# A change to a kernel

A Trainium2 kernel in raw Bass. Each change is traced through the code before it is run; then its result is given, and at the end why.

## The inputs

From the reference program:

~~~python
kernel_name = 'mk_cond_seq_d4_seqx_r8_1734e7'
~~~

The reference program's inputs, by name, type and shape:

~~~text
x: float32 [64, 32, 256]
itok_B_17_1546: int32 [64]
itok_B_1_2: int32 [64]
_lenS: int32 [64]
L0_cond_Wq: float32 [256, 256]
L0_cond_Wk: float32 [256, 256]
L0_cond_Wv: float32 [256, 256]
L0_cond_Wp: float32 [256, 256]
L0_cond_bp: float32 [256]
L0_cond_cW1: float32 [256, 1024]
L0_cond_cb1: float32 [1024]
L0_cond_cW2: float32 [1024, 256]
L0_cond_cb2: float32 [256]
L0_cond_mW1: float32 [512, 1024]
L0_cond_mb1: float32 [1024]
L0_cond_mW2: float32 [1024, 256]
L0_cond_mb2: float32 [256]
L1_cond_W_down: float32 [3, 256, 128]
L1_cond_b_down: float32 [3, 128]
L1_cond_W_up: float32 [3, 128, 256]
L1_cond_b_up: float32 [3, 256]
L1_cond_gamma: float32 [3, 256]
L1_cond_beta: float32 [3, 256]
L2_cond_W_down: float32 [3, 256, 128]
L2_cond_b_down: float32 [3, 128]
L2_cond_W_up: float32 [3, 128, 256]
L2_cond_b_up: float32 [3, 256]
L2_cond_ln_w: float32 [3, 256]
L2_cond_ln_b: float32 [3, 256]
L3_cond_W_down: float32 [3, 256, 128]
L3_cond_b_down: float32 [3, 128]
L3_cond_W_up: float32 [3, 128, 256]
L3_cond_b_up: float32 [3, 256]
L3_cond_ln_w: float32 [3, 256]
L3_cond_ln_b: float32 [3, 256]
~~~

## The kernel

This version passes the check below. Parts that the changes do not touch are left out, as marked.

~~~python
from contextlib import ExitStack
import concourse.bass as bass
from concourse import mybir
F32 = mybir.dt.float32
F32R = mybir.dt.float32r
I32 = mybir.dt.int32
ALU = mybir.AluOpType
ACT = mybir.ActivationFunctionType
AX = mybir.AxisListType
P = 128
B, T, V = 64, 32, 256
H = 4 * V
KD = 128
ROLES, LAYERS = 3, 3
VB = V // P
HB = H // P
Q = P // T
GT = 4
GR = GT * P
GB = GT * Q
NG = B // GB
AHEAD = 2
GROUPS = ((0, GR), (GR, GR), (2 * GR, GR), (3 * GR, GR // 2), (3 * GR + GR // 2, GR // 2))
NM = len(GROUPS)
WIN = P // T
NW = B // WIN
MIXED = (4, 5)
MIXED_AT = MIXED[0] * WIN
MIXED_BATCHES = len(MIXED) * WIN
WAVES = {1: (0, 1, 2, 3), 2: (4, 5, 6, 7), 3: (8, 9, 10, 11), 4: (12, 13)}
LAST = (14, 15)
SLOTS = 4
SPOTS = 14
ROLE_COLS = NW - len(MIXED) + MIXED_BATCHES
EPS = 1e-5
CW1, CW2, MW1, MW2 = 0, 2 * H, 4 * H, 8 * H
CHUNK = 1024
NCHUNK = 10
STAGES = 6
EARLY = 3
AW = 2 * V + 1
def build(nc, x, codes, roles, Wq, Wk, Wv, Wp, bp, cW1, cb1, cW2, cb2, mW1, mb1, mW2, mb2, adapters, out):
    x_rows = x.rearrange("b t v -> (b t) v")
    out_rows = out.rearrange("b t v -> (b t) v")
    with ExitStack() as ctx:
        def sb(name, shape, dt=F32, scope=ctx):
            return scope.enter_context(nc.sbuf_tensor(name, shape, dt))
        def sem(name):
            return ctx.enter_context(nc.semaphore(name))
        bank = [ctx.enter_context(nc.psum_tensor(f"bank{i}", [P, GR], F32)) for i in range(8)]
        ident = sb("ident", [P, P])
        feature_id = sb("feature_id", [P, VB])
        row_in_batch = sb("row_in_batch", [P, 1])
        row_idx = sb("row_idx", [P, NW], I32)
        role_table = sb("role_table", [1, ROLE_COLS], I32)
        cms_bias = sb("cms_bias", [P, VB, B])
        bias = sb("bias", [P, 22])
        minus_half = sb("minus_half", [P, 1])
        CB1, MB1, BP, CB2, MB2 = 0, 8, 16, 18, 20
        packed_w = nc.dram_tensor("packed_w", (P, ROLES * LAYERS, AW), F32).ap()
        packed_rows = nc.dram_tensor("packed_rows", (ROLES, LAYERS, 2, V), F32).ap()
        xT = sb("xT", [P, VB, NG * GR])
        at_hi = sb("at_hi", [P, 2, VB, GR], F32R)
        at_lo = sb("at_lo", [P, 2, VB, GR], F32R)
        class Attention:
            def __init__(self, n, banks, scope):
                self.yz = sb(f"yz{n}", [P, VB, GR], scope=scope)
                self.xr = sb(f"xr{n}", [P, GT, V], scope=scope)
                self.pd = sb(f"pd{n}", [P, GT, P], scope=scope)
                self.row_max = sb(f"row_max{n}", [P, GT], scope=scope)
                self.shifted = sb(f"shifted{n}", [P, GT, T], scope=scope)
                self.expd = sb(f"expd{n}", [P, GT, T], scope=scope)
                self.row_sum = sb(f"row_sum{n}", [P, 2, GT], scope=scope)
                self.banks = [bank[b] for b in banks]
        with ExitStack() as scope:
            first_attention = Attention(0, (4, 5), scope)
            fold = sb("fold", [P, 2, VB, V], scope=scope)
        mixed_w = [sb(f"mixed_w{w}", [P, 2, AW]) for w in MIXED]
        sb("unused", [P, 1792])
        with ExitStack() as scope:
            roles_i = sb("roles_i", [B, B + 1], I32, scope=scope)
            code_col_i = sb("code_col_i", [B, 1], I32, scope=scope)
            ones = sb("ones", [B, P], scope=scope)
            batch_id = sb("batch_id", [B, B], scope=scope)
            own_id = sb("own_id", [P, P], scope=scope)
            role_id = sb("role_id", [B, ROLES], scope=scope)
            earlier = sb("earlier", [B, B], scope=scope)
            bias_rows = sb("bias_rows", [22, P], scope=scope)
            acol_rows = sb("acol_rows", [21, P], scope=scope)
            acol = sb("acol", [P, 21], scope=scope)
            dbias = sb("dbias", [P, LAYERS * ROLES], scope=scope)
            brow = sb("brow", [ROLES * (LAYERS - 1), 2, V], scope=scope)
            rk = sb("rk", [B, 2, B + 1], scope=scope)
            same = sb("same", [B, ROLES + 1, B], scope=scope)
            counts = sb("counts", [B, ROLES + 1], scope=scope)
            counts_i = sb("counts_i", [B, ROLES], I32, scope=scope)
            left_i = sb("left_i", [B, ROLES], I32, scope=scope)
            masks = sb("masks", [B, 3, ROLES], scope=scope)
            parts = sb("parts", [B, 4, ROLES], scope=scope)
            sums = sb("sums", [B, 4], scope=scope)
            rs = sb("rs", [B, 8], scope=scope)
            onehot = sb("onehot", [B, B], scope=scope)
            code_rep = sb("code_rep", [B, P], scope=scope)
            code_col = sb("code_col", [B, 1], scope=scope)
            prep_w = sb("prep_w", [P, (LAYERS - 1) * ROLES, V], scope=scope)
            second_attention = Attention(1, (6, 7), scope)
            stage = sb("stage", [P, STAGES, CHUNK], scope=scope)
            raw = sb("raw", [P, 4, VB, V], scope=scope)
            wT = sb("wT", [P, 3, VB, V], scope=scope)
        class Slot:
            def __init__(self, n):
                self.w = sb(f"adapter_w{n}", [P, 2, AW])
                self.rows = sb(f"adapter_rows{n}", [P, 2, V])
                self.up_bias = sb(f"up_bias{n}", [P, V])
                self.x = sb(f"window_x{n}", [P, V])
                self.y = sb(f"window_y{n}", [P, V])
                self.stats = sb(f"stats{n}", [P, 6])
                self.moments = sb(f"moments{n}", [P, 2])
                self.var = sb(f"var_eps{n}", [P, 1])
                self.rstd = sb(f"rstd{n}", [P, 1])
                self.w_in = [sem(f"adapter_w_in{n}_{k}") for k in range(2)]
                self.rows_in = sem(f"adapter_rows_in{n}")
                self.stats_step = sem(f"stats_step{n}")
                self.var_ready = sem(f"var_ready{n}")
                self.rstd_ready = sem(f"rstd_ready{n}")
                self.centred = sem(f"centred{n}")
                self.x_ready = sem(f"window_x_ready{n}")
                self.stored = sem(f"stored{n}")
# ... lines 129 to 143 left out
            def __init__(self, n, sum_bank, turn_bank):
                self.w = sb(f"last_w{n}", [P, LAYERS, AW])
                self.rows = sb(f"last_rows{n}", [P, LAYERS, 2, V])
                self.up_bias = sb(f"last_up_bias{n}", [P, V])
                self.xT = sb(f"last_xT{n}", [P, VB, P])
                self.h = sb(f"last_h{n}", [P, P])
                self.x = sb(f"last_x{n}", [P, V])
                self.y = sb(f"last_y{n}", [P, V])
                self.stats = sb(f"last_stats{n}", [P, 6])
                self.moments = sb(f"last_moments{n}", [P, 2])
                self.var = sb(f"last_var_eps{n}", [P, 1])
                self.rstd = sb(f"last_rstd{n}", [P, 1])
                self.sum_bank, self.turn_bank = sum_bank, turn_bank
                self.loaded = sem(f"last_loaded{n}")
                self.turned = sem(f"last_turned{n}")
                self.xT_ready = sem(f"last_xT_ready{n}")
                self.down_done = sem(f"last_down_done{n}")
                self.h_ready = sem(f"last_h_ready{n}")
                self.up_done = sem(f"last_up_done{n}")
                self.stats_step = sem(f"last_stats_step{n}")
                self.var_ready = sem(f"last_var_ready{n}")
                self.rstd_ready = sem(f"last_rstd_ready{n}")
                self.centred = sem(f"last_centred{n}")
                self.x_ready = sem(f"last_x_ready{n}")
                self.stored = sem(f"last_stored{n}")
        last = [Last(n, bank[n], bank[(4, 6)[n]]) for n in range(len(LAST))]
        def attention(g):
            return second_attention if g == 1 else first_attention
        def high(cols):
            return c_hi[:, cols] if cols.stop <= MW1 else m_hi[:, cols.start - MW1:cols.stop - MW1]
        def low(cols):
            return c_lo[:, cols] if cols.stop <= MW1 else m_lo[:, cols.start - MW1:cols.stop - MW1]
        roles_in = sem("roles_in")
        code_in = sem("code_in")
        bias_in = sem("bias_in")
        raw_in = [sem(f"raw_in{n}") for n in range(4)]
        adapter_in = sem("adapter_in")
        rows_packed = sem("rows_packed")
        weights_packed = sem("weights_packed")
        id_consts = sem("id_consts")
        earlier_ready = sem("earlier_ready")
        more_consts = sem("more_consts")
        ident_ready = sem("ident_ready")
        row_ids = sem("row_ids")
        consts_zero = sem("consts_zero")
        route_step = sem("route_step")
        onehot_ready = sem("onehot_ready")
        code_ready = sem("code_ready")
        rows_turned = sem("rows_turned")
        sorted_ready = sem("sorted_ready")
        tables_ready = sem("tables_ready")
        half_ready = sem("half_ready")
        rows_known = sem("rows_known")
        roles_known = sem("roles_known")
        bias_turned = sem("bias_turned")
        bias_ready = sem("bias_ready")
        acol_turned = sem("acol_turned")
        acol_ready = sem("acol_ready")
        down_bias_done = sem("down_bias_done")
        down_bias_ready = sem("down_bias_ready")
        brow_summed = sem("brow_summed")
        wT_turned = sem("wT_turned")
        wT_copied = sem("wT_copied")
        folded = sem("folded")
        fold_ready = sem("fold_ready")
        chunk_hi = sem("chunk_hi")
        chunk_lo = sem("chunk_lo")
        x_in = [sem(f"x_in{g}") for g in range(NG)]
        xT_turned = sem("xT_turned")
        xT_ready = sem("xT_ready")
        y_done = sem("y_done")
        y_ready = sem("y_ready")
        scores_done = sem("scores_done")
        softmax_step = sem("softmax_step")
        shifted_ready = sem("shifted_ready")
        exp_ready = sem("exp_ready")
        pd_clear = sem("pd_clear")
        pd_ready = sem("pd_ready")
        z_done = sem("z_done")
        z_ready = sem("z_ready")
        at_done = sem("at_done")
        at_hi_ready = sem("at_hi_ready")
        at_lo_ready = sem("at_lo_ready")
        hidden_done = sem("hidden_done")
        gelu_done = sem("gelu_done")
        h_hi_ready = sem("h_hi_ready")
        h_lo_ready = sem("h_lo_ready")
        h_used = sem("h_used")
        cms_copied = sem("cms_copied")
        cms_hi_ready = sem("cms_hi_ready")
        cms_lo_ready = sem("cms_lo_ready")
        base_ready = sem("base_ready")
        mod_summed = sem("mod_summed")
        x1_ready = sem("x1_ready")
        filled = {b: sem(f"filled{b}") for b in (4, 5, 6, 7)}
        emptied = {b: sem(f"emptied{b}") for b in (4, 5, 6, 7)}
        mixed_in = [sem(f"mixed_in{w}") for w in MIXED]
        stage_in = [sem(f"stage_in{s}") for s in range(STAGES)]
        block = ctx.enter_context(nc.Block())
        def mm3(pe, o, w_hi_ap, w_lo_ap, r_hi_ap, r_lo_ap, first, last):
            pe.matmul(o, w_hi_ap, r_hi_ap, start=first, stop=False)
            pe.matmul(o, w_lo_ap, r_hi_ap, start=False, stop=False)
            return pe.matmul(o, w_hi_ap, r_lo_ap, start=False, stop=last)
        def linked(engine, counter, base):
            n = [0]
            def link(ins):
                n[0] += 1
                ins.then_inc(counter, 1)
                engine.wait_ge(counter, base + n[0])
            return link
        def quarter(q):
            return slice(q * T, (q + 1) * T)
        def two(ap):
            return ap.rearrange("p (k m) -> p k m", k=2)
        PRIMED = 1
        SOFTMAX_STEPS = 4
        core = [("H", 0), ("H", 1)]
        for n in range(HB - 2):
            core += [("D", n), ("H", n + 2)]
        core += [("D", HB - 2), ("Ha", HB), ("D", HB - 1), ("C", 0), ("Ha", HB + 1), ("Hb", HB), ("Hb", HB + 1)]
        for n in range(HB, 2 * HB - 2):
            core += [("D", n), ("H", n + 2)]
        core += [("D", 2 * HB - 2), ("D", 2 * HB - 1), ("F", 0)]
        ATTENTION = {0: {("H", 10): ("X", 2), ("H", 11): ("Y", 2), ("H", 13): ("S", 2), ("H", 14): ("P", 2),
# ... lines 268 to 271 left out
        CHUNK_AT = {("H", 2): 5, ("H", 3): 6, ("H", 4): 7, ("H", 5): 8, ("H", 6): 9}
        SPOT = {step: n for n, step in enumerate(
            [("H", n) for n in range(2, HB)] + [("H", n) for n in range(HB + 2, 2 * HB)] +
            [("D", 2 * HB - 2), ("F", 0)])}
        HALF = {step: n for n, step in enumerate(
            [("D", n) for n in range(1, HB - 1)] + [("D", n) for n in range(HB + 1, 2 * HB - 2)])}
        def turns(wave, spot):
            return [(w, spot - i) for i, w in enumerate(WAVES.get(wave, ()))]
        def ups(wave, spot):
            return [(w, at // 4) for w, at in turns(wave, spot) if at % 4 == 1 and 0 <= at // 4 < LAYERS]
        def downs(wave, spot):
            return [(w, at // 4) for w, at in turns(wave, spot) if at % 4 == 0 and 0 <= at // 4 < LAYERS]
        def norms(wave, spot):
            return [(w, at // 4) for w, at in turns(wave, spot) if at % 4 == 2 and 0 <= at // 4 < LAYERS]
        def starts(wave, spot):
            return [w for w, at in turns(wave, spot) if at == 0]
        def turned(wave, spot):
            return [(w, at // 4 + 1) for w, at in turns(wave, spot) if at % 4 == 3 and 1 <= at // 4 + 1 < LAYERS]
        def bank_of(kind, w):
            return {"U": 6, "T": 7, "S": 6 if w < SLOTS else 4, "D": 7 if w < SLOTS else 5}[kind]
        use, order = {}, {}
# ... lines 293 to 304 left out
        def item(w, layer):
            return LAYERS * (w // SLOTS) + layer
        def slot_of(w):
            return slots[w % SLOTS]
        def w_loads(w, layer):
            return sum(1 for v in range(w % SLOTS, w + 1, SLOTS) if v not in MIXED for n in range(LAYERS)
                       if item(v, n) % 2 == item(w, layer) % 2 and (v < w or n <= layer))
        def row_loads(w, layer):
            return sum((WIN if v in MIXED else 1) * (2 if n == 0 else 1) for v in range(w % SLOTS, w + 1, SLOTS)
                       for n in range(LAYERS) if v < w or n <= layer)
        def batch_w(w, layer, q):
            return slot_of(w).w[:, q, :] if q < 2 else mixed_w[MIXED.index(w)][:, q - 2, :]
        def window_w(w, layer):
            return slot_of(w).w[:, item(w, layer) % 2, :]
        def w_is_in(engine, w, layer):
            if w in MIXED:
                engine.wait_ge(mixed_in[MIXED.index(w)], 16 * WIN * (layer + 1))
            else:
                engine.wait_ge(slot_of(w).w_in[item(w, layer) % 2], 16 * w_loads(w, layer))
        def x1_needed(w):
            return PRIMED + VB * next(n + 1 for n, (first, rows) in enumerate(GROUPS) if (w + 1) * P <= first + rows)
        def columns(w):
            return slice(w * P, (w + 1) * P)
        def role_col(w):
            return w if w < MIXED[0] else w - len(MIXED) + MIXED_BATCHES
        ADAPTER_DMAS = LAYERS + (LAYERS - 1) * (2 + VB + 1)
        @block.sync
        def _(sp):
            sp.dma_start(roles_i[:, 0:B], roles.partition_broadcast(B)).then_inc(roles_in, 16)
            for n, w in enumerate((Wq, Wk, Wv, Wp)):
                sp.dma_start(raw[:, n, :, :], w.rearrange("(k p) m -> p k m", p=P)).then_inc(raw_in[n], 16)
            for at, n, b in ((CB1, 8, cb1), (MB1, 8, mb1), (BP, 2, bp), (CB2, 2, cb2), (MB2, 2, mb2)):
                sp.dma_start(bias_rows[at:at + n, :], b.rearrange("(j p) -> j p", p=P)).then_inc(bias_in, 16)
            n = 0
            for w, k in ((cW1, 1), (cW2, 4), (mW1, 1), (mW2, 4)):
                rows = w.rearrange("(c k p) m -> c p k m", k=k, p=P)
                for c in range(rows.shape[0]):
                    if n == EARLY:
                        for g in range(AHEAD):
                            sp.wait_ge(x_in[g], 16 * GT)
                    if n >= STAGES:
                        sp.wait_ge(chunk_lo, n - STAGES + 1)
# ... lines 347 to 350 left out
            for layer, (wd, bd, wu, bu, gamma, beta) in enumerate(adapters):
                sp.dma_start(acol_rows[3 * layer:3 * layer + 3, :], bd).then_inc(adapter_in, 16)
                if layer > 0:
                    at = 9 + 6 * (layer - 1)
                    sp.dma_start(acol_rows[at:at + 6, :], bu.rearrange("r (k p) -> (r k) p", p=P)).then_inc(adapter_in, 16)
                    for k in range(VB):
                        sp.dma_start(prep_w[:, ROLES * (layer - 1):ROLES * layer, k * KD:(k + 1) * KD],
# ... lines 358 to 374 left out
            for layer in range(LAYERS):
                sp.dma_start(w4[:, :, layer, 2 * V:AW],
                             dbias[:, ROLES * layer:ROLES * (layer + 1)].rearrange("p (r a) -> p r a", a=1),
                             allow_slow_non_contiguous=True).then_inc(weights_packed, 16)
            sp.wait_ge(roles_known, 1)
            sp.wait_ge(at_done, AHEAD)
# ... lines 381 to 386 left out
            def role(n):
                return sp.value_load(role_table[0:1, n:n + 1], min_val=0, max_val=ROLES - 1)
            def load_w(o, which, layer, counter):
                sp.dma_start(o, packed_w[:, bass.ds(which * LAYERS + layer, 1), :].rearrange("p a m -> p (a m)"))\
                    .then_inc(counter, 16)
            def load_rows(o, which, layer, n, counter):
                sp.dma_start(o, all_rows[bass.ds(which * LAYERS + layer, 1), :].to_broadcast([n, 2 * V]))\
                    .then_inc(counter, 16)
            def load_up_bias(o, which, n, counter):
                sp.dma_start(o, adapters[0][3][bass.ds(which, 1), :].to_broadcast([n, V])).then_inc(counter, 16)
# ... lines 397 to 414 left out
            def window_rows(w, layer):
# ... lines 416 to 419 left out
                if w in MIXED:
                    for q in range(WIN):
                        load_rows(flat[quarter(q), :], roles_of[w][q], layer, T, slot.rows_in)
                        if layer == 0:
                            load_up_bias(slot.up_bias[quarter(q), :], roles_of[w][q], T, slot.rows_in)
                else:
                    load_rows(flat, roles_of[w][0], layer, P, slot.rows_in)
                    if layer == 0:
                        load_up_bias(slot.up_bias[:, :], roles_of[w][0], P, slot.rows_in)
            def last_weights():
                sp.wait_ge(h_used, PRIMED + 2 * HB * (NM - 1) + HB)
                for n, w in enumerate(LAST):
                    roles_of[w] = [role(role_col(w))]
                    sp.dma_start(last[n].w[:, :, :], packed_w[:, bass.ds(roles_of[w][0] * LAYERS, LAYERS), :])\
                        .then_inc(last[n].loaded, 16)
                    load_up_bias(last[n].up_bias[:, :], roles_of[w][0], P, last[n].loaded)
            def last_rows():
                for n, w in enumerate(LAST):
                    sp.dma_start(last[n].rows[:, :, :, :].rearrange("p l n v -> p (l n v)"),
                                 packed_rows.rearrange("r l n v -> r (l n v)")[bass.ds(roles_of[w][0], 1), :]
                                 .to_broadcast([P, LAYERS * 2 * V])).then_inc(last[n].loaded, 16)
# ... lines 441 to 451 left out
        def _(pool):
            pool.iota(batch_id[:, :], [[1, B]], base=0, channel_multiplier=0,
                      allow_small_or_imprecise_dtypes=True).then_inc(id_consts, 1)
            pool.iota(own_id[:, :], [[0, P]], base=0, channel_multiplier=1,
                      allow_small_or_imprecise_dtypes=True).then_inc(id_consts, 1)
            pool.iota(role_id[:, :], [[1, ROLES]], base=0, channel_multiplier=0,
                      allow_small_or_imprecise_dtypes=True).then_inc(id_consts, 1)
            pool.memset(ident[:, :], 0.0).then_inc(consts_zero, 1)
            pool.wait_ge(consts_zero, 1)
            pool.affine_select(out=ident[:, :], in_=ident[:, :], compare_op=ALU.not_equal, fill=1.0, base=0,
                               pattern=[[-1, P]], channel_multiplier=1).then_inc(ident_ready, 1)
            for q in range(Q):
                if q:
                    pool.wait_ge(row_ids, q)
                pool.iota(row_in_batch[quarter(q), :], [[1, 1]], base=0, channel_multiplier=1,
                          allow_small_or_imprecise_dtypes=True).then_inc(row_ids, 1)
            pool.wait_ge(row_ids, Q)
            pool.memset(ones[:, :], 1.0).then_inc(more_consts, 1)
            pool.iota(feature_id[:, :], [[P, VB]], base=0, channel_multiplier=1,
                      allow_small_or_imprecise_dtypes=True).then_inc(more_consts, 1)
            pool.memset(minus_half[:, :], -0.5).then_inc(half_ready, 1)
            pool.wait_ge(rows_known, 1)
            def gather(g):
                for t in range(GT):
                    pool.indirect_dma_start(out=attention(g).xr[:, t, :], out_offset=None, in_=x_rows,
                                            in_offset=bass.IndirectOffsetOnAxis(ap=row_idx[:, g * GT + t:g * GT + t + 1],
                                                                                axis=0)).then_inc(x_in[g], 16)
            def store(x_tile, w, counter):
                pool.indirect_dma_start(out=out_rows, out_offset=bass.IndirectOffsetOnAxis(ap=row_idx[:, w:w + 1], axis=0),
                                        in_=x_tile[:, :], in_offset=None,
                                        bounds_check=B * T - 1, oob_is_err=False).then_inc(counter, 16)
# ... lines 483 to 489 left out
            def before(wave, spot):
                for w, layer in norms(wave, spot):
                    if layer == LAYERS - 1:
                        pool.wait_ge(slot_of(w).x_ready, item(w, layer) + 1)
                        store(slot_of(w).x, w, slot_of(w).stored)
            def after(wave, spot):
                for w, layer in ups(wave, spot):
                    slot, k = slot_of(w), item(w, layer)
                    pool.wait_ge(slot.var_ready, k + 1)
                    pool.tensor_tensor(slot.rstd[:, :], slot.var[:, :], minus_half[:, :], ALU.pow)\
                        .then_inc(slot.rstd_ready, 1)
# ... lines 501 to 521 left out
        def _(act):
# ... lines 523 to 525 left out
            def turned_weights(n):
                act.wait_ge(wT_turned, n + 1)
                act.activation(wT[:, n, :, :], two(bank[n][:, :]), ACT.Copy).then_inc(wT_copied, 1)
            def folded_weights(n):
                act.wait_ge(folded, n + 1)
                act.activation(fold[:, n, :, :], two(bank[(3, 0)[n]][:, :]), ACT.Copy).then_inc(fold_ready, 1)
            def chunks(first, last_chunk):
                for c in range(first, last_chunk):
                    act.wait_ge(stage_in[c % STAGES], 16 * (c // STAGES + 1))
                    act.activation(high(slice(c * CHUNK, (c + 1) * CHUNK)), stage[:, c % STAGES, :], ACT.Copy)\
                        .then_inc(chunk_hi, 1)
            def attention_part(stage_name, g):
                a = attention(g)
                if stage_name == "X":
                    act.wait_ge(xT_turned, g + 1)
                    for vb in range(VB):
                        act.activation(xT[:, vb, bass.ts(g, GR)], a.banks[vb][:, :], ACT.Copy).then_inc(xT_ready, 1)
                if stage_name == "Y":
                    act.wait_ge(y_done, g + 1)
                    for vb in range(VB):
                        act.activation(a.yz[:, vb, :], a.banks[vb][:, :], ACT.Copy).then_inc(y_ready, 1)
                if stage_name == "S":
                    act.wait_ge(shifted_ready, g + 1)
                    act.activation(a.expd[:, :, :], a.shifted[:, :, :], ACT.Exp, scale=float(V) ** -0.5)\
                        .then_inc(exp_ready, 1)
                if stage_name == "Z":
                    act.wait_ge(z_done, g + 1)
                    for vb in range(VB):
                        act.activation(a.yz[:, vb, :], a.banks[vb][:, :], ACT.Copy).then_inc(z_ready, 1)
                if stage_name == "B":
                    act.wait_ge(at_done, g + 1)
                    for vb in range(VB):
                        act.activation(at_hi[:, g % 2, vb, :], a.banks[vb][:, :], ACT.Identity,
                                       bias=bias[:, BP + vb:BP + vb + 1]).then_inc(at_hi_ready, 1)
            def part(step, n, g):
# ... lines 561 to 574 left out
            def after(wave, spot):
                for w, layer in downs(wave, spot):
# ... lines 577 to 581 left out
                    if w in MIXED:
                        for q in range(WIN):
                            ins = act.activation(window_h[:, n % 2, quarter(q)], bank[b][:, quarter(q)], ACT.Gelu,
                                                 bias=batch_w(w, layer, q)[:, 2 * V:AW])
                    else:
# ... lines 587 to 589 left out
            def half(wave, spot):
                for w, layer in turned(wave, spot):
                    n = order["T", w, layer]
                    act.wait_ge(filled[7], use["T", w, layer] + 1)
                    if n >= 2:
                        read_by = next(t[1:] for t, m in order.items() if t[0] == "T" and m == n - 2)
                        act.wait_ge(filled[bank_of("D", read_by[0])], use["D", *read_by] + 1)
                    act.activation(window_xT[:, n % 2, :, :], two(bank[7][:, 0:V]), ACT.Copy).then_inc(emptied[7], 1)
            def last_part(stage_name, tail, layer):
                if stage_name == "turn":
                    act.wait_ge(tail.turned, layer + 1)
                    act.activation(tail.xT[:, :, :], two(tail.turn_bank[:, 0:V]), ACT.Copy).then_inc(tail.xT_ready, 1)
                if stage_name == "down":
                    act.wait_ge(tail.down_done, layer + 1)
                    act.activation(tail.h[:, :], tail.turn_bank[:, 0:P], ACT.Gelu,
                                   bias=tail.w[:, layer, 2 * V:AW]).then_inc(tail.h_ready, 1)
# ... lines 606 to 647 left out
        def _(dve):
# ... lines 649 to 685 left out
            dve.tensor_scalar(onehot[:, :], batch_id[:, :], place, None, ALU.is_equal).then_inc(onehot_ready, 1)
            dve.wait_ge(code_in, 16)
            link(dve.tensor_copy(code_col[:, :], code_col_i[:, :]))
            dve.wait_ge(more_consts, 2)
            dve.tensor_scalar(code_rep[:, :], ones[:, :], code_col[:, :], None, ALU.mult).then_inc(code_ready, 1)
            dve.wait_ge(rows_turned, 1)
            dve.wait_ge(row_ids, Q)
            dve.tensor_scalar(row_idx[:, :], bank[7][:, 0:NW], float(T), row_in_batch[:, :],
                              ALU.mult, ALU.add).then_inc(rows_known, 1)
            def sorted_tables():
                dve.wait_ge(sorted_ready, 1)
                dve.tensor_copy(role_table[:, :], bank[6][0:1, B:B + ROLE_COLS]).then_inc(roles_known, 1)
                dve.wait_ge(bias_ready, 1)
                for vb in range(VB):
                    ins = dve.tensor_scalar(cms_bias[:, vb, :], bank[6][:, 0:B], feature_id[:, vb:vb + 1],
                                            bias[:, CB2 + vb:CB2 + vb + 1], ALU.is_equal, ALU.add)
                ins.then_inc(tables_ready, 1)
            def down_biases():
                dve.wait_ge(acol_ready, 1)
                dve.tensor_copy(dbias[:, 0:ROLES], acol[:, 0:ROLES]).then_inc(down_bias_ready, 1)
                dve.wait_ge(down_bias_done, 1)
                dve.tensor_tensor(dbias[:, ROLES:ROLES * LAYERS], acol[:, ROLES:ROLES * LAYERS],
                                  bank[7][:, 0:ROLES * (LAYERS - 1)], ALU.subtract).then_inc(down_bias_ready, 1)
            def chunks(first, last_chunk):
                for c in range(first, last_chunk):
                    cols = slice(c * CHUNK, (c + 1) * CHUNK)
                    dve.wait_ge(chunk_hi, c + 1)
                    dve.tensor_tensor(low(cols), stage[:, c % STAGES, :], high(cols).bitcast(F32),
                                      ALU.subtract).then_inc(chunk_lo, 1)
            def attention_part(stage_name, g):
                a = attention(g)
                if stage_name == "S":
                    link = linked(dve, softmax_step, SOFTMAX_STEPS * g)
                    dve.wait_ge(scores_done, g + 1)
                    scores = a.banks[0][:, 0:GT * T].rearrange("p (i t) -> p i t", t=T)
                    link(dve.tensor_reduce(a.row_max[:, :], scores, AX.X, ALU.max))
                    dve.tensor_tensor(a.shifted[:, :, :], scores, a.row_max[:, :].unsqueeze(2).to_broadcast([P, GT, T]),
                                      ALU.subtract).then_inc(shifted_ready, 1)
                if stage_name == "P":
                    link = linked(dve, softmax_step, SOFTMAX_STEPS * g + 1)
                    dve.wait_ge(exp_ready, g + 1)
                    link(dve.tensor_reduce(a.row_sum[:, 0, :], a.expd[:, :, :], AX.X, ALU.add))
                    link(dve.reciprocal(a.row_sum[:, 1, :], a.row_sum[:, 0, :]))
                    link(dve.tensor_tensor(a.expd[:, :, :], a.expd[:, :, :],
                                           a.row_sum[:, 1, :].unsqueeze(2).to_broadcast([P, GT, T]), ALU.mult))
                    dve.wait_ge(pd_clear, 2)
                    for q in range(Q):
                        ins = dve.transpose(a.pd[quarter(q), :, quarter(q)], a.expd[quarter(q), :, :])
                    ins.then_inc(pd_ready, 1)
                if stage_name == "B":
                    dve.wait_ge(at_hi_ready, VB * (g + 1))
                    for vb in range(VB):
                        dve.scalar_tensor_tensor(at_lo[:, g % 2, vb, :], a.banks[vb][:, :], bias[:, BP + vb:BP + vb + 1],
                                                 at_hi[:, g % 2, vb, :].bitcast(F32), ALU.add, ALU.subtract)\
                            .then_inc(at_lo_ready, 1)
            def part(step, n, g):
                first, size = GROUPS[g]
                rows, cols, batches = slice(0, size), slice(first, first + size), slice(first // T, (first + size) // T)
                if step in ("H", "Hb"):
                    dve.wait_ge(h_hi_ready, 2 * HB * g + n + 1)
                    dve.tensor_tensor(h_lo[:, n % 2, rows], h_full[:, n % 2, rows], h_hi[:, n % 2, rows].bitcast(F32),
                                      ALU.subtract).then_inc(h_lo_ready, 1)
                if step == "C":
                    dve.wait_ge(h_used, PRIMED + 2 * HB * g + HB)
                    for vb in range(VB):
                        dve.tensor_tensor(
                            cms[:, vb, rows].rearrange("p (b t) -> p b t", t=T),
                            bank[2 + vb][:, rows].rearrange("p (b t) -> p b t", t=T),
                            cms_bias[:, vb, batches].unsqueeze(2).to_broadcast([P, size // T, T]), ALU.add)\
                            .then_inc(cms_copied, 1)
                    for vb in range(VB):
                        dve.wait_ge(cms_hi_ready, VB * (g + 1))
                        dve.tensor_tensor(cms_lo[:, vb, rows], cms[:, vb, rows], cms_hi[:, vb, rows].bitcast(F32),
                                          ALU.subtract).then_inc(cms_lo_ready, 1)
                if step == "H" and n - HB - 2 in range(VB):
                    vb = n - HB - 2
                    dve.tensor_tensor(xT[:, vb, cols], xT[:, vb, cols], cms[:, vb, rows], ALU.add).then_inc(base_ready, 1)
                if step == "F":
                    dve.wait_ge(h_used, PRIMED + 2 * HB * (g + 1))
                    dve.wait_ge(base_ready, VB * (g + 1))
                    for vb in range(VB):
                        dve.scalar_tensor_tensor(cms[:, vb, rows], bank[2 + vb][:, rows], bias[:, MB2 + vb:MB2 + vb + 1],
                                                 xT[:, vb, cols], ALU.add, ALU.add).then_inc(mod_summed, 1)
                    for vb in range(VB):
                        dve.wait_ge(mod_summed, VB * g + vb + 1)
                        dve.tensor_scalar(xT[:, vb, cols], cms[:, vb, rows], 0.0, 1.0, ALU.max, ALU.min)\
                            .then_inc(x1_ready, 1)
            def before(wave, spot):
                for w, layer in norms(wave, spot):
                    slot, k = slot_of(w), item(w, layer)
                    dve.wait_ge(slot.rstd_ready, k + 1)
                    dve.wait_ge(slot.centred, k + 1)
                    dve.scalar_tensor_tensor(slot.x[:, :], slot.y[:, :], slot.rstd[:, :], slot.rows[:, 1, :],
                                             ALU.mult, ALU.add).then_inc(slot.x_ready, 1)
                for w in starts(wave, spot - 1):
                    slot, b = slot_of(w), bank_of("S", w)
                    dve.wait_ge(slot.rows_in, 16 * row_loads(w, 0))
                    dve.wait_ge(filled[b], use["S", w, 0] + 1)
                    if w >= SLOTS:
                        dve.wait_ge(slot.stored, 16 * (w // SLOTS))
                    dve.tensor_tensor(slot.x[:, :], bank[b][:, 0:V], slot.up_bias[:, :], ALU.add).then_inc(emptied[b], 1)
                for w, layer in ups(wave, spot):
                    slot, k = slot_of(w), item(w, layer)
                    dve.wait_ge(filled[6], use["U", w, layer] + 1)
                    if layer == 0:
                        dve.wait_ge(emptied[bank_of("S", w)], use["S", w, 0] + 1)
                    else:
                        dve.wait_ge(slot.x_ready, k)
                    dve.tensor_tensor(slot.y[:, :], bank[6][:, 0:V], slot.x[:, :], ALU.add).then_inc(emptied[6], 1)
            def after(wave, spot):
                for w, layer in ups(wave, spot):
                    slot, k = slot_of(w), item(w, layer)
                    dve.wait_ge(emptied[6], use["U", w, layer] + 1)
                    dve.bn_stats(slot.stats[:, :], slot.y[:, :]).then_inc(slot.stats_step, 1)
                    dve.wait_ge(slot.stats_step, 2 * k + 1)
                    dve.bn_aggr(slot.moments[:, :], slot.stats[:, :]).then_inc(slot.stats_step, 1)
                    dve.wait_ge(slot.stats_step, 2 * k + 2)
                    dve.tensor_scalar(slot.var[:, :], slot.moments[:, 1:2], EPS, None, ALU.add).then_inc(slot.var_ready, 1)
                    dve.wait_ge(slot.rows_in, 16 * row_loads(w, layer))
                    dve.scalar_tensor_tensor(slot.y[:, :], slot.y[:, :], slot.moments[:, 0:1], slot.rows[:, 0, :],
                                             ALU.subtract, ALU.mult).then_inc(slot.centred, 1)
            def last_sum(tail):
                dve.wait_ge(tail.loaded, 16 * 3)
                dve.wait_ge(tail.turned, 1)
                dve.tensor_tensor(tail.x[:, :], tail.sum_bank[:, 0:V], tail.up_bias[:, :], ALU.add).then_inc(tail.x_ready, 1)
            def last_stats(tail, layer):
                dve.wait_ge(tail.up_done, layer + 1)
                dve.bn_stats(tail.stats[:, :], tail.sum_bank[:, 0:V]).then_inc(tail.stats_step, 1)
            def last_centre(tail, layer):
                dve.wait_ge(tail.stats_step, 2 * layer + 1)
                dve.bn_aggr(tail.moments[:, :], tail.stats[:, :]).then_inc(tail.stats_step, 1)
                dve.wait_ge(tail.stats_step, 2 * layer + 2)
                dve.tensor_scalar(tail.var[:, :], tail.moments[:, 1:2], EPS, None, ALU.add).then_inc(tail.var_ready, 1)
                dve.scalar_tensor_tensor(tail.y[:, :], tail.sum_bank[:, 0:V], tail.moments[:, 0:1],
                                         tail.rows[:, layer, 0, :], ALU.subtract, ALU.mult).then_inc(tail.centred, 1)
            def last_norm(tail, layer):
                dve.wait_ge(tail.centred, layer + 1)
                dve.wait_ge(tail.rstd_ready, layer + 1)
                dve.scalar_tensor_tensor(tail.x[:, :], tail.y[:, :], tail.rstd[:, :], tail.rows[:, layer, 1, :],
                                         ALU.mult, ALU.add).then_inc(tail.x_ready, 1)
            for a in (first_attention, second_attention):
                dve.memset(a.pd[:, :, :], 0.0).then_inc(pd_clear, 1)
            chunks(0, 2)
            sorted_tables()
            chunks(2, 3)
            attention_part("S", 0)
            attention_part("P", 0)
            chunks(3, 4)
            attention_part("S", 1)
            attention_part("P", 1)
            chunks(4, 5)
            attention_part("B", 0)
            for g in range(NM):
                for step in core:
                    if step == ("F", 0):
                        part(*step, g)
                    if step in SPOT:
                        before(g, SPOT[step])
                    if step != ("F", 0):
                        part(*step, g)
                    if g == 0 and step == ("H", 1):
                        attention_part("B", 1)
                    if step in SPOT:
                        after(g, SPOT[step])
                    if g == 0 and step in CHUNK_AT:
                        chunks(CHUNK_AT[step], CHUNK_AT[step] + 1)
                    if g == 0 and step == ("H", 7):
                        down_biases()
                    if step in ATTENTION.get(g, {}):
                        attention_part(*ATTENTION[g][step])
            one, other = last
            last_sum(one)
            last_sum(other)
            for layer in range(LAYERS):
                last_stats(one, layer)
                last_centre(one, layer)
                last_norm(one, layer)
                last_stats(other, layer)
                last_centre(other, layer)
                last_norm(other, layer)
        @block.tensor
        def _(pe):
            pe.sem_inc(h_used, PRIMED)
            def turn_weights(n):
                pe.wait_ge(raw_in[n], 16)
                for eb in range(VB):
                    for db in range(VB):
                        ins = pe.transpose(bank[n][:, eb * V + db * P:eb * V + (db + 1) * P],
                                           raw[:, n, db, eb * P:(eb + 1) * P], ident[:, :])
                ins.then_inc(wT_turned, 1)
            def fold_weights(n, lhs, rhs):
                for db in range(VB):
                    for eb in range(VB):
                        ins = pe.matmul(bank[(3, 0)[n]][:, db * V:(db + 1) * V], lhs[:, eb, db * P:(db + 1) * P],
                                        rhs[:, eb, :], start=(eb == 0), stop=(eb == VB - 1))
                ins.then_inc(folded, 1)
# ... lines 882 to 884 left out
            for q in range(Q):
                ins = pe.matmul(bank[7][quarter(q), 0:NW], own_id[0:B, quarter(q)], onehot[:, q:B:Q],
                                start=True, stop=True)
            ins.then_inc(rows_turned, 1)
            turn_weights(1)
            pe.wait_ge(code_ready, 1)
            pe.matmul(bank[6][:, 0:B], code_rep[:, :], onehot[:, :], start=True, stop=True)
            ends = MIXED_AT + MIXED_BATCHES
            for at, cols in ((0, slice(0, MIXED_AT, WIN)), (MIXED[0], slice(MIXED_AT, ends)),
                             (MIXED[0] + MIXED_BATCHES, slice(ends, B, WIN))):
                n = len(range(B)[cols])
                ins = pe.matmul(bank[6][0:1, B + at:B + at + n], rk[:, 1, B:B + 1], onehot[:, cols], start=True, stop=True)
            ins.then_inc(sorted_ready, 1)
            pe.wait_ge(wT_copied, 2)
            fold_weights(0, wT[:, 0], wT[:, 1])
            turn_weights(2)
            pe.wait_ge(bias_in, 16 * 5)
            pe.wait_ge(fold_ready, 1)
            pe.transpose(bank[3][:, 0:22], bias_rows[:, :], ident[0:22, 0:22]).then_inc(bias_turned, 1)
            def attention_part(stage_name, g):
                a, first = attention(g), g * GR
                if stage_name == "X":
                    pe.wait_ge(x_in[g], 16 * GT)
                    if g == 1:
                        pe.wait_ge(tables_ready, 1)
                    if g > 1:
                        pe.wait_ge(at_hi_ready, VB * (1 if g == 2 else 3))
                        pe.wait_ge(at_lo_ready, VB * (1 if g == 2 else 3))
                    for vb in range(VB):
                        for i in range(GT):
                            ins = pe.transpose(a.banks[vb][:, i * P:(i + 1) * P], a.xr[:, i, vb * P:(vb + 1) * P],
                                               ident[:, :])
                    ins.then_inc(xT_turned, 1)
                if stage_name == "Y":
                    pe.wait_ge(xT_ready, VB * (g + 1))
                    for ob in range(VB):
                        for k in range(VB):
                            ins = pe.matmul(a.banks[ob][:, :], fold[:, 0, k, ob * P:(ob + 1) * P],
                                            xT[:, k, bass.ds(first, GR)], start=(k == 0), stop=(k == VB - 1))
                    ins.then_inc(y_done, 1)
                if stage_name == "S":
                    pe.wait_ge(y_ready, VB * (g + 1))
                    for i in range(GT):
                        for k in range(VB):
                            for q in range(Q):
                                at = i * P + q * T
                                ins = pe.matmul(a.banks[0][quarter(q), i * T:(i + 1) * T], a.yz[:, k, at:at + T],
                                                xT[:, k, bass.ds(first + at, T)], start=(k == 0), stop=(k == VB - 1))
                    ins.then_inc(scores_done, 1)
                if stage_name == "Z":
                    pe.wait_ge(pd_ready, g + 1)
                    for vb in range(VB):
                        for i in range(GT):
                            ins = pe.matmul(a.banks[vb][:, i * P:(i + 1) * P], a.xr[:, i, vb * P:(vb + 1) * P],
                                            a.pd[:, i, :], start=True, stop=True)
                    ins.then_inc(z_done, 1)
                if stage_name == "A":
                    pe.wait_ge(z_ready, VB * (g + 1))
                    for ob in range(VB):
                        for k in range(VB):
                            ins = pe.matmul(a.banks[ob][:, :], fold[:, 1, k, ob * P:(ob + 1) * P], a.yz[:, k, :],
                                            start=(k == 0), stop=(k == VB - 1))
                    ins.then_inc(at_done, 1)
            def down_biases():
                pe.wait_ge(acol_ready, 1)
                for layer in range(1, LAYERS):
                    for r in range(ROLES):
                        at = ROLES * (layer - 1) + r
                        for k in range(VB):
                            c = 9 + VB * at + k
                            ins = pe.matmul(bank[7][:, at:at + 1], prep_w[:, at, k * KD:(k + 1) * KD],
                                            acol[:, c:c + 1], start=(k == 0), stop=(k == VB - 1))
                ins.then_inc(down_bias_done, 1)
            def part(step, n, g):
                first, size = GROUPS[g]
                rows, own, ring = slice(0, size), slice(first % GR, first % GR + size), first // GR % 2
                if step in ("H", "Ha", "Hb"):
                    w, j = (CW1, n) if n < HB else (MW1, n - HB)
                    k_all = VB if n < HB else 2 * VB
                    ks = range(VB) if step == "Ha" else range(VB, 2 * VB) if step == "Hb" else range(k_all)
                    if step != "Hb":
                        pe.wait_ge(gelu_done, PRIMED + 2 * HB * g + max(n - 1, 0))
                    if n == 0:
                        pe.wait_ge(at_hi_ready, VB * (first // GR + 1))
                        pe.wait_ge(at_lo_ready, VB * (first // GR + 1))
                    if g == 0 and n in (0, HB):
                        pe.wait_ge(chunk_lo, 2 if n == 0 else 8)
                    o = bank[n % 2][:, rows]
                    if n == HB and step == "Hb":
                        for k in ks:
                            cols = slice(w + k * H, w + k * H + P)
                            pe.wait_ge(cms_hi_ready, VB * g + k - VB + 1)
                            pe.matmul(o, high(cols), cms_hi[:, k - VB, rows], start=False, stop=False)
                            pe.matmul(o, low(cols), cms_hi[:, k - VB, rows], start=False, stop=False)
                        pe.wait_ge(cms_lo_ready, VB * (g + 1))
                        for k in ks:
                            ins = pe.matmul(o, high(slice(w + k * H, w + k * H + P)), cms_lo[:, k - VB, rows],
                                            start=False, stop=(k == k_all - 1))
                        ins.then_inc(hidden_done, 1)
                        return
# ... lines 985 to 1010 left out
            def after(wave, spot):
                for w, layer in ups(wave, spot):
# ... lines 1013 to 1016 left out
                    if w in MIXED:
                        for q in range(WIN):
                            ins = pe.matmul(bank[6][quarter(q), 0:V], window_h[:, n % 2, quarter(q)],
                                            batch_w(w, layer, q)[:, V:2 * V], start=True, stop=True)
                    else:
                        ins = pe.matmul(bank[6][:, 0:V], window_h[:, n % 2, :], window_w(w, layer)[:, V:2 * V],
                                        start=True, stop=True)
                    ins.then_inc(filled[6], 1)
                for w, layer in downs(wave, spot):
# ... lines 1026 to 1033 left out
                    for q in range(WIN if w in MIXED else 1):
                        cols = quarter(q) if w in MIXED else slice(0, P)
                        weights = batch_w(w, layer, q) if w in MIXED else window_w(w, layer)
                        for vb in range(VB):
# ... lines 1038 to 1058 left out
            def last_first_sum(n):
                tail, w = last[n], LAST[n]
                for vb in range(VB):
                    ins = pe.transpose(tail.sum_bank[:, vb * P:(vb + 1) * P], xT[:, vb, columns(w)], ident[:, :])
                ins.then_inc(tail.turned, 1)
            def last_turn(n, layer):
                tail = last[n]
                pe.wait_ge(tail.x_ready, layer + 1)
                pe.wait_ge(tail.h_ready, layer)
                for vb in range(VB):
                    ins = pe.transpose(tail.turn_bank[:, vb * P:(vb + 1) * P], tail.x[:, vb * P:(vb + 1) * P], ident[:, :])
                ins.then_inc(tail.turned, 1)
            def last_residual(n, layer):
                tail = last[n]
                pe.wait_ge(tail.x_ready, layer + 1)
                pe.matmul(tail.sum_bank[:, 0:V], ident[:, :], tail.x[:, :], start=True, stop=False)
            def last_down(n, layer):
                tail, w = last[n], LAST[n]
                if layer > 0:
                    pe.wait_ge(tail.xT_ready, layer)
                for vb in range(VB):
                    ins = pe.matmul(tail.turn_bank[:, 0:P], tail.w[:, layer, vb * KD:(vb + 1) * KD],
                                    xT[:, vb, columns(w)] if layer == 0 else tail.xT[:, vb, :],
                                    start=(vb == 0), stop=(vb == VB - 1))
                ins.then_inc(tail.down_done, 1)
            def last_up(n, layer):
                tail = last[n]
                pe.wait_ge(tail.h_ready, layer + 1)
                pe.matmul(tail.sum_bank[:, 0:V], tail.h[:, :], tail.w[:, layer, V:2 * V],
                          start=False, stop=True).then_inc(tail.up_done, 1)
            attention_part("X", 0)
            pe.wait_ge(wT_copied, 3)
# ... lines 1091 to 1139 left out
_ADAPTER = [("W_down", "b_down", "W_up", "b_up", "gamma", "beta"),
            ("W_down", "b_down", "W_up", "b_up", "ln_w", "ln_b"),
            ("W_down", "b_down", "W_up", "b_up", "ln_w", "ln_b")]
_INS = ["x", "itok_B_17_1546", "itok_B_1_2"] + ["L0_cond_" + n for n in (
    "Wq", "Wk", "Wv", "Wp", "bp", "cW1", "cb1", "cW2", "cb2", "mW1", "mb1", "mW2", "mb2")]
_INS_ADAPTERS = [[f"L{i + 1}_cond_{n}" for n in names] for i, names in enumerate(_ADAPTER)]
def kernel(**inputs):
# ... lines 1147 to 1152 left out
    def declare(name):
        a = _np.ascontiguousarray(inputs[name])
        arrays[f"in_{name}"] = a
        return nc.dram_tensor(f"in_{name}", a.shape, _mybir.dt.from_np(a.dtype), kind="ExternalInput").ap()
    args = [declare(n) for n in _INS]
    adapters = [[declare(n) for n in names] for names in _INS_ADAPTERS]
    out = nc.dram_tensor("out_0", (64, 32, 256), _mybir.dt.float32, kind="ExternalOutput").ap()
# ... lines 1160 to 1163 left out
~~~

## The check

Each version is built for the chip and then run in the instruction-level simulator with its race detector on. The run must end, and the outputs must be finite and agree with the reference within bounds. A version can fail by a data race, a semaphore race, a deadlock, NaN or inf, wrong values, a read of memory that it has not written, or a refusal by the build. The simulator fills memory that was never written with NaN and refuses most reads of bytes that still belong to an earlier tile. The race detector takes semaphore waits and drains, with what follows from them, as order. Queue order serves between TensorE's matmuls and transposes, except in the row-tile case below; on another engine it does not order a compute instruction's write after an earlier compute instruction's read, whatever the distance. It also counts as data races, when nothing orders them, two engines on one PSUM bank and 32-partition quadrant, reads included; two matmuls from different row tiles of one tiling mode into one bank and quadrant; and two Pool instructions in which different Q7 cores both read or both write the same 16 partitions, the cores being counted from each operand's start partition. A wait on an engine's compute instruction covers its earlier compute instructions. Most reads of SBUF or PSUM bytes last written under another tensor's name are refused, padding included.

## Change 1, to the kernel above

~~~diff
--- before.py
+++ after.py
@@ -66,7 +66,6 @@
             def __init__(self, n, banks, scope):
                 self.yz = sb(f"yz{n}", [P, VB, GR], scope=scope)
                 self.xr = sb(f"xr{n}", [P, GT, V], scope=scope)
-                self.pd = sb(f"pd{n}", [P, GT, P], scope=scope)
                 self.row_max = sb(f"row_max{n}", [P, GT], scope=scope)
                 self.shifted = sb(f"shifted{n}", [P, GT, T], scope=scope)
                 self.expd = sb(f"expd{n}", [P, GT, T], scope=scope)
@@ -76,7 +75,7 @@
             first_attention = Attention(0, (4, 5), scope)
             fold = sb("fold", [P, 2, VB, V], scope=scope)
         mixed_w = [sb(f"mixed_w{w}", [P, 2, AW]) for w in MIXED]
-        sb("unused", [P, 1792])
+        sb("unused", [P, 1280])
         with ExitStack() as scope:
             roles_i = sb("roles_i", [B, B + 1], I32, scope=scope)
             code_col_i = sb("code_col_i", [B, 1], I32, scope=scope)
@@ -217,8 +216,7 @@
         softmax_step = sem("softmax_step")
         shifted_ready = sem("shifted_ready")
         exp_ready = sem("exp_ready")
-        pd_clear = sem("pd_clear")
-        pd_ready = sem("pd_ready")
+        probs_ready = sem("probs_ready")
         z_done = sem("z_done")
         z_ready = sem("z_ready")
         at_done = sem("at_done")
@@ -728,10 +726,7 @@
                     link(dve.reciprocal(a.row_sum[:, 1, :], a.row_sum[:, 0, :]))
                     link(dve.tensor_tensor(a.expd[:, :, :], a.expd[:, :, :],
                                            a.row_sum[:, 1, :].unsqueeze(2).to_broadcast([P, GT, T]), ALU.mult))
-                    dve.wait_ge(pd_clear, 2)
-                    for q in range(Q):
-                        ins = dve.transpose(a.pd[quarter(q), :, quarter(q)], a.expd[quarter(q), :, :])
-                    ins.then_inc(pd_ready, 1)
+                    dve.transpose(a.shifted[:, :, :], a.expd[:, :, :]).then_inc(probs_ready, 1)
                 if stage_name == "B":
                     dve.wait_ge(at_hi_ready, VB * (g + 1))
                     for vb in range(VB):
@@ -823,8 +818,6 @@
                 dve.wait_ge(tail.rstd_ready, layer + 1)
                 dve.scalar_tensor_tensor(tail.x[:, :], tail.y[:, :], tail.rstd[:, :], tail.rows[:, layer, 1, :],
                                          ALU.mult, ALU.add).then_inc(tail.x_ready, 1)
-            for a in (first_attention, second_attention):
-                dve.memset(a.pd[:, :, :], 0.0).then_inc(pd_clear, 1)
             chunks(0, 2)
             sorted_tables()
             chunks(2, 3)
@@ -932,11 +925,13 @@
                                                 xT[:, k, bass.ds(first + at, T)], start=(k == 0), stop=(k == VB - 1))
                     ins.then_inc(scores_done, 1)
                 if stage_name == "Z":
-                    pe.wait_ge(pd_ready, g + 1)
+                    pe.wait_ge(probs_ready, g + 1)
                     for vb in range(VB):
                         for i in range(GT):
-                            ins = pe.matmul(a.banks[vb][:, i * P:(i + 1) * P], a.xr[:, i, vb * P:(vb + 1) * P],
-                                            a.pd[:, i, :], start=True, stop=True)
+                            for q in range(Q):
+                                at = i * P + q * T
+                                ins = pe.matmul(a.banks[vb][:, at:at + T], a.xr[quarter(q), i, vb * P:(vb + 1) * P],
+                                                a.shifted[quarter(q), i, :], start=True, stop=True)
                     ins.then_inc(z_done, 1)
                 if stage_name == "A":
                     pe.wait_ge(z_ready, VB * (g + 1))
~~~

### Trace

1. The diff, hunk by hunk.
   - `Attention` loses `pd` ([P, GT, P]).
   - `unused` goes from 1792 to 1280 columns.
   - The semaphores `pd_clear` and `pd_ready` become `probs_ready`.
   - DVE stage "P": four transposes into `a.pd` and the wait on `pd_clear` become one transpose of `a.expd` into `a.shifted`, incrementing `probs_ready`.
   - DVE start: the two `memset`s of `pd` are gone.
   - PE stage "Z": waits on `probs_ready`; one K=128 matmul per (vb, i) becomes four matmuls over `quarter(q)`, each reading `a.xr[quarter(q), ...]` and `a.shifted[quarter(q), i, :]` and writing `a.banks[vb][:, at:at + T]`.

2. Space, first scope.
   - `pd0` took GT*P*4 = 2048 bytes per partition. `unused` shrinks from 7168 to 5120 bytes, also 2048.
   - With each tensor rounded up to 32 bytes (an assumption), the first scope was yz 4096 + xr 4096 + pd 2048 + row_max 32 + shifted 512 + expd 512 + row_sum 32 + fold 4096 = 15424. The overlay was two `mixed_w` at 4128 plus 7168 = 15424.
   - Now the scope is 13376 and the overlay 8256 + 5120 = 13376. Equality is kept, so the second scope still starts past `fold`.
   - The footprint falls, so a space refusal is not in question.

3. Space, what `mixed_w` covers. Its 8256 bytes run 64 bytes past `yz0` and `xr0`. Those 64 bytes were the head of `pd0`; now they are `row_max0` and the head of `shifted0`. Can a `mixed_w` load land before `shifted0` is last read? Its last reader is PE "Z" of the last group on `first_attention`, which also reads `xr0`, under the same load. A load ordered after that read of `xr0` is ordered after the `shifted0` read too. The load's own waits are in left-out lines.

4. Space, second scope. Tensors after `second_attention` (`stage`, `raw`, `wT`) move 2048 bytes nearer the scope's start, so later tensors cover different parts of them. The holders in lines 129 to 143 and several waits are left out, so this overlay cannot be settled here.

5. Semaphores. `pd_clear` had two increments, both in the removed `memset` loop, and one wait, also removed. `pd_ready` had one increment and one wait, both replaced. `probs_ready` rises by 1 per group, and "Z" waits for g + 1: 1 for g=0, 2 for g=1, 4 for g=3. All increments come from DVE and the values are reached in turn. No printed line still names the old semaphores. SOFTMAX_STEPS stays 4: one link in "S", three in "P", both unchanged.

6. The DVE transpose.
   - Source and destination are [128, 4, 32] fp32 in SBUF. The Trainium skill's VectorE page says this engine transposes 32×32 blocks independently, so block (q, i) stays at partitions 32q..32q+31, columns 32i..32i+31.
   - `expd[row, i, key]` therefore becomes `shifted[key, i, row]` inside each quarter. This matches the old blocks `pd[quarter(q), i, quarter(q)]`.
   - Its input comes from the normalising `tensor_tensor`, which goes through `link`, so its increment is waited for.

7. Reuse of `shifted`. Does the transpose write while ACT still reads for `Exp`? DVE waits `exp_ready >= g + 1` at the head of "P", and that increment sits on the activation reading `shifted`. The write after read is ordered. In the other direction, "S" of group 2 writes `shifted0` after `scores_done >= 3`. That PE increment comes after the "Z" matmuls of group 0 in PE order, and a wait on it covers PE's earlier compute instructions.

8. Values in "Z". The old product summed 128 keys, with zeros outside the diagonal block. For output columns at..at+31, only keys in quarter q had nonzero weight. The new product contracts exactly those 32 keys: `lhsT` is [32, 128], `rhs` is [32, 32], the output is [128, 32]. For i=0, q=0..3 gives columns 0, 32, 64, 96; for i=3, q=3 gives 480..511. All 512 columns are written once with `start=True, stop=True`. A later `first_mm` clears bits only, and nothing accumulates afterwards, so the arithmetic agrees. Both operands begin at partition 32q, a permitted row position.

9. Where those matmuls sit in the array. K is 32 and the operands start at partitions 0, 32, 64 and 96, so by the Trainium skill's TensorE page they occupy row groups 0, 1, 2 and 3, and such tiles run concurrently. The output starts at partition 0 with M=128, so every one writes all four quadrants of `a.banks[vb]`.

10. Is anything ordering two neighbours? For g=0, vb=0, i=0: q=0 writes bank 4 columns 0..31 from row tile 0, and q=1 writes bank 4 columns 32..63 from row tile 32. They stand directly after one another with no semaphore between; only the last of the 32 carries `then_inc(z_done, 1)`. The middle trip vb=0, i=2 and the last, vb=1, i=3, q=2 to 3 on bank 5, repeat the pattern. Disjoint columns do not separate them: the Trainium skill's PSUM page says different row tiles may not access one bank at the same time, and that colliding ones raise a collision even on TensorE. The check states that queue order does not serve across row tiles.

11. Comparison with stage "S", which also loops over q. There `lhsT` is `a.yz[:, k, at:at + T]`, K=128 and M=32, with output at `bank[quarter(q)]`. Those are column tiles in different quadrants, all from a full row span. That is the permitted arrangement, and "Z" is not of that form.

12. Weighing. The row-tile conflict in "Z" is present for every group from g=0 and does not depend on timing. The overlay shift in step 4 is unresolved and only possible, and values and counts hold. The forecast is a data race in PSUM, between the q=0 and q=1 matmuls on bank 4.

Verdict before the run: it fails with a data race (chance of passing: 4 in 100).

### Result

The version failed with a data race.

~~~text
PsumBankConflict: PSUM bank conflict (core 0): PE WRITE(bank4) and the earlier PE WRITE(bank4) both use PSUM bank 4, partitions 0-31, and nothing orders them: the earlier instruction is PE instruction #118 and engine PE is only synchronized with PE instructions through #85. PSUM collision: two Tensor Engine matmuls from different row tiles (stationary operands at SBUF partitions 0 and 32, tiling mode 32x128) write the same PSUM bank quadrant (partitions 0-127 and 0-127) without ordering. The PE array runs different row tiles of one tiling mode concurrently; on trn2 this is NRT error 1004 (PSUM_COLLISION) at 4 or more fp32 columns per matmul and silently wrong sums at 1-2 columns.
Prior Instruction I-3558 :  PE Matmult wait:S[probs_ready]>=1 out=[dt.float32@bank4_set:[[512, 128], [1, 32]]] in=[dt.float32@shifted0_set:[[128, 32], [1, 32]], dt.float32@xr0_set:[[1024, 32], [1, 128]]] start_tensor_calc=True stop_tensor_calc=True tile_size=(32, 128) tile_position=(0, 0) 
Current Instruction I-3559 :  PE Matmult out=[dt.float32@bank4_set+32:[[512, 128], [1, 32]]] in=[dt.float32@shifted0_set+4096:[[128, 32], [1, 32]], dt.float32@xr0_set+32768:[[1024, 32], [1, 128]]] start_tensor_calc=True stop_tensor_calc=True tile_size=(32, 128) tile_position=(32, 0) 
~~~

## Trying a fix

Steps 9 and 10 found this: I-3558 and I-3559 are the q=0 and q=1 matmuls of stage "Z", stationary operands at partitions 0 and 32, both writing bank 4, partitions 0-127. The repair tried here orders every change of row tile; two banks cannot separate four tiles.

~~~diff
--- before.py
+++ after.py
@@ -218,4 +218,5 @@
         exp_ready = sem("exp_ready")
         probs_ready = sem("probs_ready")
+        z_step = sem("z_step")
         z_done = sem("z_done")
         z_ready = sem("z_ready")
@@ -927,11 +928,13 @@
                 if stage_name == "Z":
                     pe.wait_ge(probs_ready, g + 1)
-                    for vb in range(VB):
-                        for i in range(GT):
-                            for q in range(Q):
+                    for q in range(Q):
+                        if q:
+                            pe.wait_ge(z_step, (Q - 1) * g + q)
+                        for vb in range(VB):
+                            for i in range(GT):
                                 at = i * P + q * T
                                 ins = pe.matmul(a.banks[vb][:, at:at + T], a.xr[quarter(q), i, vb * P:(vb + 1) * P],
                                                 a.shifted[quarter(q), i, :], start=True, stop=True)
-                    ins.then_inc(z_done, 1)
+                        ins.then_inc(z_done if q == Q - 1 else z_step, 1)
                 if stage_name == "A":
                     pe.wait_ge(z_ready, VB * (g + 1))
~~~

Each quarter's eight matmuls share one row tile, and the next quarter starts only after the last of them has completed. `z_step` rises three times per group, so the waits ask for 3g+1 to 3g+3; `z_done` still rises once. The semaphore total returns to that before change 1. The shifted overlay of step 4 remains the main risk, but the printed wait `at_done` at AHEAD likely covers the second attention's tensors. Chance of passing: 86 in 100.

The patched version passed the check.

The run confirms that three waits per group on `z_step` close the conflict, and that counts, values and overlay hold in the simulator; the patched version was not run on a chip. The patch cures the fault and keeps change 1 except for the order of the loops in "Z", where q is now outermost. It gives up the overlap of different row tiles in "Z". The forecast's reading of the overlay waits guessed at left-out lines.

## Why change 1 failed

The deciding rule is the one cited in step 10: TensorE writes from different row tiles of one tiling mode must not reach one bank and quadrant at once, disjoint columns included. A chip would be harmed too: at four or more fp32 columns per matmul it raises error 1004. Before the change, each K=128 matmul spanned all row groups, so "Z" had no second row tile to run beside it.

The trace in hindsight. Step 10 decided it, and step 9 supplied the row groups; both hold. Step 7 rested on left-out lines for the claim that "Z" of group 0 precedes the scores of group 2 in PE order. Steps 3 and 4 left the overlay open because lines are missing. The failing run stopped at the bank conflict and settled none of this. The patched version keeps the smaller layout and the single transpose, and its pass bears out the values of step 8 and shows no fault in the overlay.

To carry over. When a matmul is split along its contraction into pieces that occupy different row tiles of one tiling mode, check whether the pieces write the same PSUM bank and quadrant with nothing ordering them; disjoint columns do not separate them.
